# A change to a kernel

A Trainium2 kernel in Tile. Each change is traced through the code before it is run; then its result is given, and at the end why.

## The inputs

From the reference program:

~~~python
kernel_name = 'mk_pixart_seq_d2_seqx_r4_8dd993'
~~~

The reference program's inputs, by name, type and shape:

~~~text
x: float32 [16, 256, 256]
cond_1024: float32 [16, 256]
ctx_768: float32 [16, 256, 192]
L0_xcond_ln1_w: float32 [256]
L0_xcond_ln1_b: float32 [256]
L0_xcond_g1_w: float32 [256, 256]
L0_xcond_g1_b: float32 [256]
L0_xcond_b1_w: float32 [256, 256]
L0_xcond_b1_b: float32 [256]
L0_xcond_ln2_w: float32 [256]
L0_xcond_ln2_b: float32 [256]
L0_xcond_g2_w: float32 [256, 256]
L0_xcond_g2_b: float32 [256]
L0_xcond_b2_w: float32 [256, 256]
L0_xcond_b2_b: float32 [256]
L0_xcond_sa_wq: float32 [256, 1024]
L0_xcond_sa_wkv: float32 [256, 2048]
L0_xcond_sa_wo: float32 [1024, 256]
L0_xcond_sa_bo: float32 [256]
L0_xcond_ca_lnc_w: float32 [192]
L0_xcond_ca_lnc_b: float32 [192]
L0_xcond_ca_wq: float32 [256, 1024]
L0_xcond_ca_wkv: float32 [192, 2048]
L0_xcond_ca_wo: float32 [1024, 256]
L0_xcond_ca_bo: float32 [256]
L0_xcond_ff_w1: float32 [256, 1024]
L0_xcond_ff_b1: float32 [1024]
L0_xcond_ff_w2: float32 [1024, 256]
L0_xcond_ff_b2: float32 [256]
L1_xcond_ln1_w: float32 [256]
L1_xcond_ln1_b: float32 [256]
L1_xcond_ln2_w: float32 [256]
L1_xcond_ln2_b: float32 [256]
L1_xcond_ln3_w: float32 [256]
L1_xcond_ln3_b: float32 [256]
L1_xcond_Wqkv: float32 [256, 768]
L1_xcond_bqkv: float32 [768]
L1_xcond_Wos: float32 [256, 256]
L1_xcond_bos: float32 [256]
L1_xcond_Wq: float32 [256, 256]
L1_xcond_bq: float32 [256]
L1_xcond_Wk: float32 [192, 256]
L1_xcond_bk: float32 [256]
L1_xcond_Wv: float32 [192, 256]
L1_xcond_bv: float32 [256]
L1_xcond_Woc: float32 [256, 256]
L1_xcond_boc: float32 [256]
L1_xcond_W1: float32 [256, 1024]
L1_xcond_b1: float32 [1024]
L1_xcond_W2: float32 [1024, 256]
L1_xcond_b2: float32 [256]
L1_xcond_Wmod: float32 [256, 1536]
L1_xcond_bmod: float32 [1536]
~~~

## The kernel

This version passes the check below. Parts that the changes do not touch are left out, as marked.

~~~python
from contextlib import ExitStack
import numpy as np
import concourse.bass as bass
import concourse.tile as tile
from concourse import mybir
from concourse.masks import make_identity
from concourse._compat import with_exitstack
F32 = mybir.dt.float32
I32 = mybir.dt.int32
AF = mybir.ActivationFunctionType
ALU = mybir.AluOpType
AX = mybir.AxisListType
P = 128
N = 256
D = 256
DC = 192
CW = 96
# ... lines 18 to 20 left out
KC = D // P
SUM_HIGH = 1e15
# ... lines 23 to 26 left out
    ("L0_xcond_ln2_w", D, P), ("L0_xcond_ln2_b", D, P), ("L0_xcond_g2_b", D, P), ("L0_xcond_b2_b", D, P),
    ("L0_xcond_ff_b1", 4 * D, P), ("L0_xcond_ca_lnc_w", D, P), ("L0_xcond_ca_lnc_b", D, P),
    ("L1_xcond_ln1_w", D, P), ("L1_xcond_ln1_b", D, P), ("L1_xcond_ln2_w", D, P), ("L1_xcond_ln2_b", D, P),
    ("L1_xcond_ln3_w", D, P), ("L1_xcond_ln3_b", D, P), ("L1_xcond_bmod", 6 * D, P), ("L1_xcond_b1", 4 * D, P),
    ("L1_xcond_bqkv", 2 * D, P), ("L1_xcond_bq", D, P), ("L1_xcond_bk", D, P),
]
@with_exitstack
# ... lines 34 to 40 stand in the diff
    work = ctx.enter_context(tc.tile_pool(name="work", bufs=2))
    stat = ctx.enter_context(tc.tile_pool(name="stat", bufs=4))
    psum = ctx.enter_context(tc.tile_pool(name="psum", bufs=1, space=bass.MemoryType.PSUM))
    banks = psum.tile([P, 8, 512], F32, name="banks")
    def bank(i, *inner):
        flat = banks[:, i, :]
# ... lines 47 to 60 stand in the diff
    }))
    ident = work.tile([P, P], F32, tag="ctx", name="ident")
    make_identity(nc, ident)
    neg_half = const.tile([P, NT], F32, name="neg_half")
    nc.gpsimd.memset(neg_half, -0.5)
    ones = const.tile([P, 1], F32, name="ones")
    nc.gpsimd.memset(ones, 1.0)
    fold = const.tile([P, 32], F32, name="fold")
    mask = const.tile([P, 6], F32, name="mask")
    rope = const.tile([P, 2, N], F32, name="rope")
    dram = ctx.enter_context(tc.tile_pool(name="dram", bufs=1, space=bass.MemoryType.DRAM))
    sums_seen = dram.tile([4 * NB, 4, 4, N], F32, name="sums_seen")
# ... lines 73 to 76 left out
    rows = work.tile([n_rows, P], F32, tag="m0", name="rows")
    cols = const.tile([P, n_rows], F32, name="cols")
    def column(name, c):
        r, _, w = row_of[name]
        return cols[0:w, r + c : r + c + 1]
# ... lines 82 to 86 left out
    cond = work.tile([NB, D], F32, tag="m1", name="cond")
# ... lines 88 to 95 left out
        for _ in range(n):
# ... lines 97 to 99 left out
    def condition():
# ... lines 101 to 111 left out
        pr = bank(4, n_rows)
# ... lines 113 to 115 left out
        w = wpool.tile([P, KC, 2, D], F32, tag="mod", name=f"mod_{name}", bufs=1)
# ... lines 117 to 123 left out
        addend = stat.tile([P, KC, NB], F32, tag="add", name=f"add_{name}", bufs=4)
# ... lines 125 to 143 left out
    def modulation_turned(name, at, w, *vectors):
# ... lines 145 to 150 left out
        flat = work.tile([32, 2 * D], F32, tag="m0", name=f"flat_{name}")
        nc.gpsimd.memset(flat, 0.0)
        nc.scalar.copy(flat[0:NB], pm)
        blocks = work.tile([32, 2 * KC, 4, 32], F32, tag="m1", name=f"blocks_{name}")
# ... lines 155 to 168 left out
        at = 2 * (i - 1) * D
# ... lines 170 to 176 left out
    def chunked(src, p=P):
# ... lines 178 to 182 left out
    def wtile(shape, tag, name, bufs=1):
        return wpool.tile(shape, F32, tag=tag, name=name, bufs=bufs)
    def load_layer0_attention(kind, part, between=None):
        halves = [slice(i * 512, (i + 1) * 512) for i in range(4)]
        wkv_src = chunked(a[f"{kind}_wkv"])
        w = {}
        if part in ("first", "last"):
            i = ("first", "last").index(part)
            wk, wq = (wtile([P, 2, 512], f"w{n}{i}", f"w{n}{i}_{kind}") for n in "kq")
# ... lines 192 to 197 left out
            w["wv"] = wtile([P, 2, H * 64], "wv", f"wv_{kind}")
# ... lines 199 to 208 left out
        w = wtile([P, KC, 3 * D], "wv", "wqkv_b")
# ... lines 210 to 216 left out
    def load_layer1_cross(part):
        if part != "early":
            return {}
        wqk = wtile([P, 2, 2, D], "wk0", "wqk_c")
        nc.sync.dma_start(out=wqk[:, 0], in_=chunked(a["L1_xcond_Wq"]))
        nc.sync.dma_start(out=wqk[:, 1], in_=chunked(a["Wk_filled"]))
        wv = wtile([P, 2, D], "wk1", "wv_c")
# ... lines 224 to 230 left out
    def load_ffn(w1n, w2n, b1n, b2n, key, part):
        if part in ("first", "last"):
            i = ("first", "last").index(part)
            w1 = wtile([P, KC, 2 * D], f"wq{i}", f"w1{i}_{key}")
# ... lines 235 to 242 left out
    def zero_values():
        for i in range(2):
            wide_v.append(work.tile([P, NT, 8, 64], F32, tag="v", name=f"wide_v{i}"))
# ... lines 246 to 298 left out
    def fetched_context(turned, name):
        raw = work.tile([P, 2, N], F32, tag="fetched", name=f"fetched_{name}")
        for g in range(4):
            tail = 4 + g % 2
            nc.sync.dma_start(
                out=raw[32 * g : 32 * g + 32],
# ... lines 305 to 312 stand in the diff
    ctx_tiles = {}
    def load_ctx(job):
        b, key = job["b"], job["key"]
        if job["layer"] == 0:
            t = work.tile([P, NT, DC], F32, tag="ctx", name=f"ctx_{key}")
            nc.sync.dma_start(out=t, in_=a["ctx_768"][b].rearrange("(t p) d -> p t d", p=P))
# ... lines 319 to 322 left out
    def prepare_moments(job):
        job["moments"] = moments(xs[job["b"]], job["key"])
    def prepare_norm(job):
        job["turned"] = turn(normalized(xs[job["b"]], job.pop("moments"), D, job["key"]), 4, job["key"])
        add_bias(job)
    def add_bias(job):
        x = xs[job["b"]]
        for t in range(NT):
            nc.gpsimd.tensor_tensor(x[:, t, :], x[:, t, :], job["phase"]["w"]["bo"], ALU.add)
    def context_moments(job):
        if job["cross"] and job["layer"] == 0:
            job["cmoments"] = moments(ctx_tiles[job["key"]], f"c{job['key']}")
    def prepare_context(job):
        if job["cross"] and job["layer"] == 0:
            key = job["key"]
            found = job.pop("cmoments")
            job["cturned"] = turn_context(normalized(ctx_tiles.pop(key), found, DC, f"c{key}"), f"c{key}")
    def prepare_fetch(job):
        job["hraw"] = fetched(job.pop("turned"), 4, job["key"])
        if "cturned" in job:
            job["craw"] = fetched_context(job.pop("cturned"), f"c{job['key']}")
# ... lines 344 to 353 stand in the diff
        elif job["layer"] == 0:
            job["kT"] = affine(
                job.pop("craw"), P,
                lambda c: column("L0_xcond_ca_lnc_w", c), lambda c: column("L0_xcond_ca_lnc_b", c),
                "cT", f"cT_{key}",
            )
    def layer0_values(job):
        w, key, kT = job["phase"]["w"], job["key"], job["kT"]
        job["v"] = work.tile([P, NT, H * 64], F32, tag="v", name=f"v_{key}")
        halves = [slice(half * 512, (half + 1) * 512) for half in range(2)]
        places = [[bank(6 - 2 * t + half, 512) for half in range(2)] for t in range(NT)]
        for t in range(NT):
            for pv, cut in zip(places[t], halves):
                for k in range(1 if job["cross"] else 2):
                    product(pv, kT[:, k, t * P : (t + 1) * P], w["wv"][:, k, cut], k == 0, k == 1)
        for t in range(NT if job["cross"] else 0):
            for g in range(2):
                for half, (pv, cut) in enumerate(zip(places[t], halves)):
                    r, m = slice(64 * half, 64 * half + 64), slice(64 * g, 64 * g + 64)
                    nc.tensor.matmul(
                        pv[m], kT[r, 1, t * P + 64 * g : t * P + 64 * g + 64], w["wv"][r, 1, cut],
                        start=False, stop=True,
                    )
        for t in range(NT):
            for pv, cut in zip(places[t], halves):
                nc.scalar.copy(job["v"][:, t, cut], pv)
    def layer1_values(job, at, t):
        w, kT = job["phase"]["w"], job["kT"]
        if t == 0:
            if not wide_v:
                zero_values()
            job["v"] = wide_v[job["index"] % 2]
        pv = bank(at, NT, D)[:, t, :]
        for k in range(2):
            product(pv, kT[:, k, t * P : (t + 1) * P], w["wv"][:, k, :], k == 0, k == 1)
        nc.vector.tensor_tensor(
            job["v"][:, t].rearrange("p q (r e) -> p q r e", e=16)[:, :, 0:4:3, :],
            pv.rearrange("p (q r e) -> p q r e", r=2, e=16),
            w["bv"].rearrange("p (q r e) -> p q r e", r=2, e=16), ALU.add,
        )
# ... lines 394 to 402 left out
    def stage_rotary(job, u, half, first_bank):
        w, key, cross = job["phase"]["w"], job["key"], job["cross"]
        at = (2 * (u % 2) + half) * P
# ... lines 406 to 426 left out
    def stage_a(job, c, at):
        w, key = job["phase"]["w"], job["key"]
        cut = slice(c * P, (c + 1) * P)
        pq = bank(at, 2, N)
        for s, (wt, src) in enumerate(((w["wq"], job["hT"]), (w["wk"], job["kT"]))):
            for k in range(2):
                product(pq[:, s, :], wt[:, k, cut], src[:, k, :], k == 0, k == 1)
        q = work.tile([P, N], F32, tag="ctx", name=f"q_{key}_{c}")
        nc.vector.tensor_scalar(q, pq[:, 0, :], w["bq"](c), None, ALU.add)
        k1 = work.tile([P, 2, N], F32, tag=("both", "squares")[c], name=f"k_{key}_{c}", bufs=1)
        nc.vector.scalar_tensor_tensor(
            k1, pq[:, 1:2, :].to_broadcast([P, 2, N]), w["bk"](c),
            mask[:, 0:2].rearrange("p (e o) -> p e o", o=1).to_broadcast([P, 2, N]), ALU.add, ALU.mult,
        )
        for e in range(2):
            job["qk"][2 * c + e] = (q, k1[:, e, :])
    def stage_s(job, u, at):
        key = job["key"]
        pair = job["qk"].pop(u)
# ... lines 446 to 459 left out
        for p in range(2):
            pr = work.tile([P, 2, NT, N], F32, tag="pr", name=f"pr_{key}_{u}_{p}", bufs=4)
            sc = banks[:, at + 2 * p : at + 2 * p + 2, :].rearrange("p h (t n) -> p h t n", n=N)
            parts = 2 if job["layer"] == 1 and u % 2 == 0 and p == 0 else 1
            for i in range(parts):
                one = slice(i, i + 1) if parts == 2 else slice(0, 2)
# ... lines 466 to 468 left out
    def stage_t(job, u, p):
        pr = job["pr"][u][p]
        if p == 0:
            job["both"] = work.tile([P, 4, N], F32, tag="both", name=f"both_{job['key']}_{u}", bufs=1)
        nc.vector.tensor_tensor(job["both"][:, 2 * p : 2 * p + 2, :], pr[:, :, 0, :], pr[:, :, 1, :], ALU.add)
    def stage_turn(job, u):
        job["squares"] = work.tile([P, 32, 32], F32, tag="squares", name=f"squares_{job['key']}_{u}", bufs=1)
# ... lines 476 to 482 left out
    def sum_up(job, at):
        key = job["key"]
        total = bank(at, 32)
        product(total, job.pop("rows").rearrange("p u b -> p (u b)"), fold, True, True)
        r = stat.tile([P, 32], F32, tag="inv32", name=f"inv_{key}", bufs=2)
        nc.vector.reciprocal(r, total)
        n = seen[0]
        seen[0] += 1
        nc.sync.dma_start(out=sums_seen[n].rearrange("u h (b i) -> (u h b) i", i=32), in_=r)
        spread = job["spread"] = work.tile([P, 4, N], F32, tag="spread", name=f"spread_{key}", bufs=1)
        for h in range(4):
            nc.sync.dma_start(
                out=spread[32 * h : 32 * h + 32], in_=sums_seen[n][:, h, :].partition_broadcast(32)
            )
    def scale(job):
        spread = job.pop("spread")
        for u in range(4):
            part = job["raw"][u]
            nc.gpsimd.tensor_tensor(part, part, spread[:, u : u + 1, :].to_broadcast([P, 2, N]), ALU.mult)
            job["parts"].append(part)
    def layer0_sums(job, u, at):
        key, v, prs = job["key"], job["v"], job["pr"].pop(u)
        o = bank(at, 2, N)
        for half in range(2):
            for t in range(NT):
                for h in range(4):
                    col = (4 * u + h) * 64 + 32 * half
                    nc.tensor.matmul(
                        o[32 * h : 32 * h + 32, half, :], v[:, t, col : col + 32], prs[h // 2][:, h % 2, t, :],
                        start=(t == 0), stop=(t == NT - 1),
                    )
        if u % 2 == 0:
            job["halves"].append(work.tile([P, 4, N], F32, tag="part", name=f"raw_{key}_{u}", bufs=4))
        raw = job["halves"][-1][:, 2 * (u % 2) : 2 * (u % 2) + 2, :]
        nc.scalar.copy(raw, o)
        job["raw"].append(raw)
    def layer1_sums(job, c, e, at):
        key, v, prs = job["key"], job["v"], job["pr"].pop(2 * c + e)
        o = bank(at, N)
        for t in range(NT):
            for h in range(4):
                nc.tensor.matmul(
                    o[32 * h : 32 * h + 32], v[:, t, 4 * c + h, 32 * e : 32 * e + 32],
# ... lines 526 to 532 stand in the diff
            nc.scalar.activation(raw, o, AF.Copy, scale=mask[:, 0:1])
        else:
            nc.vector.scalar_tensor_tensor(raw, o, mask[:, 1:2], raw, ALU.mult, ALU.add)
        eighth = mask[:, 4 - 2 * e + c : 5 - 2 * e + c]
        if c == 0 and e == 0:
            nc.scalar.activation(sums, o, AF.Copy, scale=eighth)
        else:
            nc.vector.scalar_tensor_tensor(sums, o, eighth, sums, ALU.mult, ALU.add)
    seen = [0]
    def normalize(job):
        key, r = job["key"], job.pop("sums")
        nc.vector.reciprocal(r, r)
        n = seen[0]
        seen[0] += 1
        for h in range(4):
            nc.sync.dma_start(out=sums_seen[n, h], in_=r[32 * h : 32 * h + 32 : 8, :])
        part = job["parts"][0]
        spread = work.tile([P, 4, N], F32, tag="spread", name=f"spread_{key}", bufs=1)
# ... lines 551 to 571 stand in the diff
        folded = ph["folded"] = {2: b[0][0], 5: b[1][1]}
        for m, x, y, op in ((1, b[0][0], b[1][1], ALU.add), (3, b[0][1], b[1][1], ALU.subtract),
                            (4, b[1][0], b[0][0], ALU.subtract), (6, b[0][0], b[0][1], ALU.add),
                            (7, b[1][0], b[1][1], ALU.add)):
            if ph["kind"] == "attn":
                folded[m] = wtile([P, 4, P], "folded", f"folded_w_{m}", 5)
            elif m == 7:
                folded[m] = work.tile([P, 4, P], F32, tag="cT", name=f"folded_w_{m}")
            else:
                folded[m] = work.tile([P, 4, P], F32, tag="qk", name=f"folded_w_{m}", bufs=4)
            (nc.gpsimd if ph["kind"] == "attn" else nc.vector).tensor_tensor(folded[m], x, y, op)
    def fold_inner(job, eng, *which):
        a = [[job["halves"][k][:, :, t * P : (t + 1) * P] for k in range(2)] for t in range(2)]
        folded = job.setdefault("folded", {3: a[0][0], 4: a[1][1]})
        sums = {5: (a[0][0], a[0][1], ALU.add), 2: (a[1][0], a[1][1], ALU.add), 1: (a[0][0], a[1][1], ALU.add),
                7: (a[0][1], a[1][1], ALU.subtract), 6: (a[1][0], a[0][0], ALU.subtract)}
# ... lines 588 to 600 stand in the diff
        outer = blocks[:, 0:4:3, :]
        nc.vector.tensor_tensor(outer, outer, first[:, 0:2, :], ALU.subtract)
        nc.vector.tensor_tensor(blocks[:, 1:3, :], first[:, 0:2, :], blocks[:, 1:3, :], ALU.add)
        square = x.rearrange("p t (n i) -> p t n i", i=P)
# ... lines 605 to 611 stand in the diff
    def finish(job, at, tiles=(0, 1)):
        b, key, w = job["b"], job["key"], job["phase"]["w"]
        wt = w["wo"]
        n = 2 * len(job["parts"])
        py = bank(at, NT, D)
        for t in tiles:
            for c in range(n):
                product(
                    py[:, t, :], job["parts"][c // 2][:, c % 2, t * P : (t + 1) * P], wt[:, c, :],
                    c == 0, c == n - 1,
                )
        if tiles[-1] == 0:
            return
# ... lines 625 to 642 stand in the diff
        total = const.tile([1, 1], F32, name="total")
        nc.vector.tensor_tensor(total, both[:, 0:1], both[:, 1:2], ALU.add)
        nc.vector.tensor_scalar(flag, total, -1.0, 2.0 * P, ALU.mult, ALU.add)
    phases = [
        {"layer": 0, "kind": "attn", "cross": False, "load": lambda part: load_layer0_attention("sa", part, load_first),
         "mod_load": lambda: layer0_modulation(1, lambda: load_x(0))},
        {"layer": 0, "kind": "attn", "cross": True, "load": lambda part: load_layer0_attention("ca", part), "mod_load": None},
        {"layer": 0, "kind": "ffn", "cross": False, "mod_load": lambda: layer0_modulation(2),
         "load": lambda part: load_ffn("L0_xcond_ff_w1", "L0_xcond_ff_w2", "L0_xcond_ff_b1", "L0_xcond_ff_b2", "a", part)},
        {"layer": 1, "kind": "attn", "cross": False, "load": load_layer1_self, "mod_load": lambda: layer1_modulation(1)},
        {"layer": 1, "kind": "attn", "cross": True, "load": load_layer1_cross, "mod_load": lambda: layer1_modulation(2)},
        {"layer": 1, "kind": "ffn", "cross": False, "mod_load": lambda: layer1_modulation(3),
         "load": lambda part: load_ffn("L1_xcond_W1", "L1_xcond_W2", "L1_xcond_b1", "L1_xcond_b2", "b", part)},
    ]
    def load_first():
# ... lines 658 to 661 left out
        for dst, name in ((fold, "fold"), (mask, "mask")):
            nc.sync.dma_start(out=dst, in_=a[name])
    def load_phase(p, part):
        ph = phases[p]
        if part == "early" and ph["layer"] == 0 and p > 0:
            ph["make_mod"] = ph["mod_load"]() if ph["mod_load"] else lambda at: phases[p - 1]["mod"]
        ph.setdefault("w", {}).update(ph["load"](part))
    jobs, steps = [], []
    for p, ph in enumerate(phases):
# ... lines 671 to 676 left out
    def attention(i, layer):
        if i < len(steps):
            j, s = steps[i]
            if jobs[j]["kind"] == "attn" and jobs[j]["layer"] == layer:
                return jobs[j], s
        return None
    def scores(i):
# ... lines 684 to 690 left out
        then = attention(i + 1, 0)
# ... lines 692 to 699 left out
    for part in ("first", "last", "early"):
# ... lines 701 to 703 left out
    pr = condition()
# ... lines 705 to 707 left out
    xh = normalized(xs[0], found, D, "first")
    phases[0]["mod"] = phases[0]["make_mod"](3)
    for c in range(KC):
        for t in range(NT):
            nc.tensor.transpose(
                jobs[0]["hraw"][:, c, t * P : (t + 1) * P], xh[:, t, c * P : (c + 1) * P], ident
            )
    idle_products(3)
    prepare_input(jobs[0])
    for e in range(2):
        for half in range(2):
            rotary((jobs[0], 0), e, half)
        if e == 0:
            prepare_moments(jobs[1])
    layer0_values(jobs[0])
    scores(0)
    prepare_norm(jobs[1])
    prepare_fetch(jobs[1])
    add_bias(jobs[0])
    prepare_moments(jobs[2])
    prepare_norm(jobs[2])
    prepare_input(jobs[1])
    for i, (j, s) in enumerate(steps):
        job = jobs[j]
# ... lines 732 to 743 stand in the diff
                    load_phase(job["p"] + 1, part)
        leaving = layer0 and not ffn and job["b"] == NB - 1
        if layer0 and not ffn and job["b"] == NB - 2 and s == 1:
            load_phase(job["p"] + 1, "values")
        if leaving and s == 0:
# ... lines 749 to 802 stand in the diff
            rotary(then, 0, 0)
            stage_t(job, 2 * s + 1, 0)
            rotary(then, 0, 1)
            if late is not None and s == 1 and then:
                fold_inner(late, nc.gpsimd, 7, 6)
            if late is not None and s == 0:
                sum_up(late, 6)
            if make_mod:
                make_mod["mod"] = make_mod["make_mod"](6)
            stage_t(job, 2 * s + 1, 1)
            rotary(then, 1, 0)
            rotary(then, 1, 1)
            if leaving and s == 0:
                load_phase(job["p"] + 1, "last")
            for e in range(2):
                layer0_sums(job, 2 * s + e, 4 + e if then else e)
            stage_reduce(job, 2 * s)
            stage_turn(job, 2 * s + 1)
# ... lines 821 to 827 stand in the diff
                scale(late)
                if nxt["kind"] == "attn":
                    fold_inner(late, nc.gpsimd, 5, 2, 1)
            if nxt["kind"] == "attn" and s == 0:
                layer0_values(nxt)
            if s == 0:
                prepare_moments(third)
                context_moments(third)
                prepare_fetch(after)
            else:
# ... lines 838 to 843 stand in the diff
            then = attention(i + 1, 1)
            at = 4 * s
            if s == 0:
                prepare_fetch(after)
            if then:
                stage_a(then[0], then[1], at)
            for e in range(2):
                layer1_sums(job, s, e, at + 2 + e)
                if s == 1:
                    finish(prev, at + 1, (e,))
                elif nxt["kind"] == "attn":
                    layer1_values(nxt, at + 1, e)
            if s == 0 and prev["kind"] == "attn":
                normalize(prev)
            if s == 0:
                prepare_moments(third)
# ... lines 860 to 872 stand in the diff
    NB = a["x"].shape[0]
    assert NB >= 2
    const = ctx.enter_context(tc.tile_pool(name="const", bufs=1))
    resid = ctx.enter_context(tc.tile_pool(name="resid", bufs=1))
    wpool = ctx.enter_context(tc.tile_pool(name="wpool", bufs=2))
    work = ctx.enter_context(tc.tile_pool(name="work", bufs=2))
    stat = ctx.enter_context(tc.tile_pool(name="stat", bufs=4))
    psum = ctx.enter_context(tc.tile_pool(name="psum", bufs=3, space=bass.MemoryType.PSUM))
# ... lines 881 to 883 left out
    def evacuate(dst, src):
        flip[0] ^= 1
        if flip[0]:
            nc.scalar.copy(dst, src)
        else:
            nc.vector.tensor_copy(dst, src)
    ident = const.tile([P, P], F32, name="ident")
    make_identity(nc, ident)
    swap = const.tile([P, P], F32, name="swap")
# ... lines 893 to 916 left out
        for key, src in (
            ("q1", a["L1_xcond_bqkv"][0:D]), ("k1", a["L1_xcond_bqkv"][D : 2 * D]),
            ("q2", a["L1_xcond_bq"]), ("k2", a["L1_xcond_bk"]),
        ):
# ... lines 921 to 925 left out
    def column(name, c):
        r, _, w = row_of[name]
        return cols[0:w, r + c : r + c + 1]
# ... lines 929 to 938 left out
    for s, src in enumerate((cond, silu)):
# ... lines 940 to 942 left out
    pr = ps([P, n_rows], "p_rows")
# ... lines 944 to 946 left out
        w = wpool.tile([P, KC, 2, D], F32, tag="mod", name=f"mod_{name}", bufs=1)
# ... lines 948 to 950 left out
    def modulation(name, which, w, ln_w, ln_b, shift_b, scale_b):
# ... lines 952 to 961 left out
        for m in range(KC):
            one = stat.tile([P, NB], F32, tag="one", name=f"one_{name}_{m}")
# ... lines 964 to 976 left out
        at = 2 * (i - 1) * D
# ... lines 978 to 991 left out
    def chunked(src, p=P):
# ... lines 993 to 997 left out
    def wtile(shape, tag, name):
        return wpool.tile(shape, F32, tag=tag, name=name)
    def load_layer0_attention(kind):
# ... lines 1001 to 1005 left out
        for half in range(2):
            cut = slice(half * 512, (half + 1) * 512)
            nc.sync.dma_start(out=wq[:, :, cut], in_=chunked(a[pre + "wq"])[:, :, cut])
            nc.sync.dma_start(out=wkv[:, :, cut], in_=chunked(a[pre + "wkv"], kp)[:, :, cut])
            cut = slice(1024 + half * 512, 1024 + (half + 1) * 512)
# ... lines 1011 to 1045 left out
    def load_ffn(w1n, w2n, b1n, b2n, key):
        w1 = wtile([P, KC, 4 * D], "wq", f"w1_{key}")
# ... lines 1048 to 1068 left out
    def transposed(src, cw, name):
        pt = ps([cw, 2, N], f"p_{name}")
# ... lines 1071 to 1076 left out
    def affine(pt, cw, scale, bias, tag, name):
        dst = work.tile([cw, 2, N], F32, tag=tag, name=name)
        nc.scalar.activation(dst[:, 0, :], pt[:, 0, :], AF.Identity, bias=bias(0), scale=scale(0))
        nc.vector.tensor_scalar(dst[:, 1, :], pt[:, 1, :], scale(1), bias(1), ALU.mult, ALU.add)
        return dst
# ... lines 1082 to 1085 left out
        ctx_tiles[job["key"]] = t
    def prepare(job):
        b, key, w = job["b"], job["key"], job["phase"]["w"]
# ... lines 1089 to 1099 left out
        if job["cross"]:
            kp = CW
            src = ctx_tiles.pop(key)
            if job["layer"] == 0:
                pt = transposed(normalized(src, DC, f"c{key}"), CW, f"cT_{key}")
# ... lines 1105 to 1138 left out
        w, key = job["phase"]["w"], job["key"]
        pq = ps([P, 2, N], f"p_qk_{key}_{chunk}")
        for s, (wt, src) in enumerate(((w["wq"], job["hT"]), (w["wk"], job["kT"]))):
# ... lines 1142 to 1147 left out
    def stage_a(job, u):
        key = job["key"]
        if job["layer"] == 0:
            pq = project(job, u)
            plain = work.tile([P, 2, N], F32, tag="plain", name=f"plain_{key}_{u}")
            nc.scalar.copy(plain, pq)
            pw = ps([P, 2, N], f"p_sw_{key}_{u}")
            nc.tensor.matmul(pw, swap, plain, start=True, stop=True)
            turned = work.tile([P, 2, N], F32, tag="turned", name=f"turned_{key}_{u}")
            nc.gpsimd.tensor_tensor(turned, plain, rope[:, 0], ALU.mult)
            qk = work.tile([P, 2, N], F32, tag="qk", name=f"qk_{key}_{u}", bufs=4)
            nc.vector.tensor_tensor(qk, pw, rope[:, 1], ALU.mult)
            nc.gpsimd.tensor_tensor(qk, qk, turned, ALU.add)
            job["qk"][u] = (qk, 0, 64)
        elif u % 2 == 0:
            chunk = u // 2
            qb, kb = (head_rows[n] + chunk for n in job["phase"]["w"]["bias"])
            pq = project(job, chunk)
            qk = work.tile([P, 2, N], F32, tag="qk", name=f"qk_{key}_{u}", bufs=4)
            nc.vector.tensor_scalar(qk[:, 0, :], pq[:, 0, :], cols[:, qb : qb + 1], 0.25, ALU.add, ALU.mult)
            nc.scalar.activation(qk[:, 1, :], pq[:, 1, :], AF.Identity, bias=cols[:, kb : kb + 1])
            job["qk"][u] = (qk, 0, 16)
            job["qk"][u + 1] = (qk, 64, 16)
    def stage_s(job, u):
        key = job["key"]
        qk, at, hd = job["qk"].pop(u)
        step = 64 if job["layer"] == 0 else 32
        pr = work.tile([P, 2, NT, N], F32, tag="pr", name=f"pr_{key}_{u}", bufs=3)
# ... lines 1176 to 1194 left out
    def stage_t(job, u):
        key = job["key"]
        pr, inv = job["soft"].pop(u)
        prTs = []
        for j in range(2):
            pt = psum.tile([P, 2, N], F32, tag="t", name=f"p_t_{key}_{u}_{j}", bufs=2)
# ... lines 1201 to 1209 left out
    def stage_o(job, u):
        key = job["key"]
# ... lines 1212 to 1225 left out
        if u % units == 0:
            job["o"].append(work.tile([P, NT, 2 * units * hd], F32, tag="o", name=f"o_{key}_{u}", bufs=3))
        dst = job["o"][-1][:, :, (u % units) * 2 * hd : (u % units + 1) * 2 * hd]
# ... lines 1229 to 1233 left out
        b, key = job["b"], job["key"]
        py = ps([P, NT, D], f"p_y_{key}")
# ... lines 1236 to 1242 left out
    def finish_attention(job):
        key = job["key"]
        n = 8 if job["layer"] == 0 else 2
        parts = []
        for i in range(n // 2):
            src = job["o"][i // 2][:, :, (i % 2) * 2 * P : (i % 2 + 1) * 2 * P]
            oT = work.tile([P, 2, N], F32, tag="part", name=f"oT_{key}_{i}", bufs=6)
# ... lines 1250 to 1252 left out
    def ffn_hidden(job, u):
        w, key = job["phase"]["w"], job["key"]
        ph = ps([P, 2, N], f"p_h_{key}_{u}")
        g = work.tile([P, 2, N], F32, tag="part", name=f"g_{key}_{u}", bufs=6)
        for c in range(2):
            for k in range(KC):
                nc.tensor.matmul(
                    ph[:, c, :], w["w1"][:, k, (2 * u + c) * P : (2 * u + c + 1) * P], job["hT"][:, k, :],
                    start=(k == 0), stop=(k == KC - 1),
                )
        for c in range(2):
            nc.scalar.activation(g[:, c, :], ph[:, c, :], AF.Gelu, bias=column(w["b1"], 2 * u + c))
        job["parts"].append(g)
    def finish(job):
        if job["kind"] == "ffn":
            add_to_x(job, job["parts"], job["phase"]["w"]["w2"], 8)
        else:
            finish_attention(job)
        if job["last"]:
            nc.sync.dma_start(out=out[job["b"]].rearrange("(t p) d -> p t d", p=P), in_=xs[job["b"]])
    phases = [
# ... lines 1274 to 1283 left out
    def load_phase(p):
        ph = phases[p]
        make_mod = ph["mod_load"]() if ph["mod_load"] else None
        ph["w"] = ph["load"]()
        ph["mod"] = make_mod() if make_mod else phases[p - 1]["mod"]
    jobs, units = [], []
    for p, ph in enumerate(phases):
# ... lines 1291 to 1296 left out
    def ahead(i, stage):
# ... lines 1298 to 1316 left out
        job = jobs[j]
# ... lines 1318 to 1364 left out
def kernel(**inputs):
# ... lines 1366 to 1369 left out
    for kind in ("sa", "ca"):
# ... lines 1371 to 1384 left out
    with tile.TileContext(nc) as tc:
        with tc.tile_pool(name="verdict", bufs=1) as verdict:
# ... lines 1387 to 1392 left out
~~~

## The check

Each version is built for the chip and then run in the instruction-level simulator with its race detector on. The run must end, and the outputs must be finite and agree with the reference within bounds. A version can fail by a data race, a semaphore race, a deadlock, NaN or inf, wrong values, a read of memory that it has not written, or a refusal by the build. The simulator fills memory that was never written with NaN and refuses most reads of bytes that still belong to an earlier tile. Tile gives a tile its slot at its first write; tiles of one tag take their slots in the order in which the code first writes them, while other ready work may be reordered; a deadlock over slots is found when the kernel is built.

## Change 1, to the kernel above

~~~diff
--- before.py
+++ after.py
@@ -34,7 +34,7 @@
 def fast(ctx: ExitStack, tc: tile.TileContext, a: dict, out: bass.AP, flag):
     nc = tc.nc
     NB = a["x"].shape[0]
-    assert NB >= 11
+    assert NB >= 8 and NB % 2 == 0
     const = ctx.enter_context(tc.tile_pool(name="const", bufs=1))
     resid = ctx.enter_context(tc.tile_pool(name="resid", bufs=1))
     wpool = ctx.enter_context(tc.tile_pool(name="wpool", bufs=2))
@@ -47,14 +47,10 @@
         if len(inner) == 1:
             return flat[:, 0 : inner[0]]
         return flat[:, 0 : inner[0] * inner[1]].rearrange("p (a n) -> p a n", n=inner[1])
-    turn_of_ffn = [1]
-    def next_bank():
-        turn_of_ffn[0] = (turn_of_ffn[0] + 1) % 8
-        return turn_of_ffn[0]
-    def product(out, lhsT, rhs, start, stop):
+    def product(out, lhsT, rhs, start, stop, read_between=False):
         for g in range(4):
             cut = slice(32 * g, 32 * g + 32)
-            nc.tensor.matmul(out[cut], lhsT[:, cut], rhs, start=start, stop=stop)
+            nc.tensor.matmul(out[cut], lhsT[:, cut], rhs, start=start, stop=stop, skip_group_check=read_between)
     ctx.enter_context(tc.manual_schedule(engines={
         mybir.EngineType.PE, mybir.EngineType.DVE, mybir.EngineType.Activation, mybir.EngineType.Pool,
         mybir.EngineType.SP,
@@ -305,8 +301,8 @@
                 in_=turned[:, g : tail + 1 : tail - g].rearrange("i m t a j -> i m (t a j)"),
             )
         return raw
-    def affine(pt, cw, scale, bias, tag, name, eng=nc.gpsimd):
-        dst = work.tile([cw, 2, N], F32, tag=tag, name=name)
+    def affine(pt, cw, scale, bias, tag, name, eng=nc.gpsimd, into=None):
+        dst = work.tile([cw, 2, N], F32, tag=tag, name=name) if into is None else into
         nc.scalar.activation(dst[:, 0, :], pt[:, 0, :], AF.Identity, bias=bias(0), scale=scale(0))
         eng.tensor_scalar(dst[:, 1, :], pt[:, 1, :], scale(1), bias(1), ALU.mult, ALU.add)
         return dst
@@ -344,10 +340,17 @@
     def prepare_input(job):
         b, key = job["b"], job["key"]
         factor, addend = job["phase"]["mod"]
+        into = None
+        if job["kind"] == "ffn":
+            if b % 2 == 0:
+                job["pair"] = work.tile([P, KC, 2, N], F32, tag="v", name=f"hT_{key}")
+            else:
+                job["pair"] = jobs[job["index"] - 1]["pair"]
+            into = job["pair"][:, :, b % 2, :]
         job["hT"] = hT = affine(
             job.pop("hraw"), P,
             lambda c: factor[:, c, b : b + 1], lambda c: addend[:, c, b : b + 1], "hT", f"hT_{key}",
-            nc.vector if b == 0 and job["p"] == 0 else nc.gpsimd,
+            nc.vector if b == 0 and job["p"] == 0 else nc.gpsimd, into,
         )
         if not job["cross"]:
             job["kT"] = hT
@@ -526,7 +529,7 @@
                     prs[h // 2][:, h % 2, t, :], start=(t == 0), stop=(t == NT - 1),
                 )
         if c == 0 and e == 0:
-            job["parts"].append(work.tile([P, 4, N], F32, tag="part", name=f"oT_{key}", bufs=4)[:, 0:2, :])
+            job["parts"].append(work.tile([P, 2, N], F32, tag=f"m{job['b'] % 2}", name=f"oT_{key}"))
             job["sums"] = work.tile([P, N], F32, tag="inv", name=f"sums_{key}")
         raw, sums = job["parts"][0][:, c, :], job["sums"]
         if e == 0:
@@ -551,21 +554,111 @@
         for c in range(2):
             nc.vector.stream_shuffle(spread[:, c, :], r, [16 + 8 * c] * 16 + [8 * c] * 16)
             nc.gpsimd.tensor_tensor(part[:, c, :], part[:, c, :], spread[:, c, :], ALU.mult)
-    def ffn_hidden(job, u):
-        w, key = job["phase"]["w"], job["key"]
-        ph = bank(next_bank(), 2, N)
-        if u % 2 == 0:
-            job["halves"].append(work.tile([P, 4, N], F32, tag="part", name=f"g_{key}_{u}", bufs=4))
-        g = job["halves"][-1][:, 2 * (u % 2) : 2 * (u % 2) + 2, :]
-        for c in range(2):
-            for k in range(KC):
+    def split_weights(ph):
+        w = ph["w"]
+        a = [[w[f"w1{j}"][:, k, :] for k in range(2)] for j in range(2)]
+        if ph["layer"] == 0:
+            s12, s34 = wtile([P, 2, 512], "wk0", "split_a0"), wtile([P, 2, 512], "wk1", "split_a1")
+        else:
+            both = wtile([P, 4, 512], "wv", "split_b")
+            s12, s34 = both[:, 0:2], both[:, 2:4]
+        s1, s2, s3, s4 = ph["split"] = s12[:, 0], s12[:, 1], s34[:, 0], s34[:, 1]
+        nc.gpsimd.tensor_tensor(s1, a[1][0], a[1][1], ALU.add)
+        nc.gpsimd.tensor_tensor(s2, s1, a[0][0], ALU.subtract)
+        nc.gpsimd.tensor_tensor(s3, a[0][0], a[1][0], ALU.subtract)
+        nc.gpsimd.tensor_tensor(s4, a[0][1], s2, ALU.subtract)
+    def input_blocks(job):
+        return [[job["pair"][:, k, :, t * P : (t + 1) * P] for t in range(2)] for k in range(2)]
+    def split_input(job, part):
+        b = input_blocks(job)
+        t = work.tile([P, 2, 2, P], F32, tag="m1", name=f"split_{job['key']}_{part}")
+        job.setdefault("split", []).extend((t[:, 0], t[:, 1]))
+        t1, t2, *_ = job["split"]
+        if part == 0:
+            nc.gpsimd.tensor_tensor(t1, b[0][1], b[0][0], ALU.subtract)
+            nc.gpsimd.tensor_tensor(t2, b[1][1], t1, ALU.subtract)
+        else:
+            nc.gpsimd.tensor_tensor(t[:, 0], b[1][1], b[0][1], ALU.subtract)
+            nc.gpsimd.tensor_tensor(t[:, 1], b[1][0], t2, ALU.subtract)
+    def gelu(job, j, cut, src=None):
+        dst = job["halves"][j]
+        for i in range(4):
+            nc.scalar.activation(
+                dst[:, i, cut], dst[:, i, cut] if src is None else src[:, i, :], AF.Gelu,
+                bias=column(job["phase"]["w"]["b1"], 4 * j + i),
+            )
+    every_token, first_half, second_half = slice(0, N), slice(0, P), slice(P, N)
+    def ffn_hidden(job, q):
+        key, ph, mate = job["key"], job["phase"], jobs[job["index"] + 1]
+        a = [[ph["w"][f"w1{j}"][:, k, :] for k in range(2)] for j in range(2)]
+        b = input_blocks(job)
+        s1, s2, s3, s4 = ph["split"]
+        odd = job["b"] // 2 % 2
+        before = jobs[job["index"] - 1]
+        pending = (jobs[job["index"] - 2], before) if before["kind"] == "ffn" else None
+        main, other, side = (2 + 2 * odd, 4 - 2 * odd, 6)
+        def flat(at):
+            return banks[:, at : at + 2, :].rearrange("p b (i n) -> p (b i) n", i=2)
+        def parted(at):
+            return banks[:, at : at + 2, :].rearrange("p b (i e n) -> p (b i) e n", i=2, e=2)
+        def block(at, left, right, start):
+            for i in range(4):
                 product(
-                    ph[:, c, :], w[f"w1{u // 2}"][:, k, (2 * (u % 2) + c) * P : (2 * (u % 2) + c + 1) * P], job["hT"][:, k, :],
-                    k == 0, k == KC - 1,
+                    banks[:, at + i // 2, i % 2 * N : i % 2 * N + N].rearrange("p (e n) -> p e n", e=2),
+                    left[:, i * P : (i + 1) * P], right, start and i % 2 == 0, True, True,
                 )
-        for c in range(2):
-            nc.scalar.activation(g[:, c, :], ph[:, c, :], AF.Gelu, bias=column(w["b1"], 2 * u + c))
-        job["parts"].append(g)
+        def join(j, t, at, kept):
+            for e, one in enumerate((job, mate)):
+                for half in range(len(kept)):
+                    n = 4 // len(kept)
+                    nc.vector.tensor_tensor(
+                        one["halves"][j][:, n * half : n * half + n, t * P : (t + 1) * P],
+                        parted(at)[:, n * half : n * half + n, e, :], kept[half][:, :, e, :], ALU.add,
+                    )
+        def kept(tag, n):
+            t = work.tile([P, 4, 2, P], F32, tag=tag, name=f"kept_{key}_{n}", bufs=1)
+            nc.scalar.copy(t.rearrange("p i e n -> p i (e n)"), flat(main))
+            return [t]
+        if q == 0:
+            for one in (job, mate):
+                one["halves"] = [
+                    work.tile([P, 4, N], F32, tag=("pr", "part")[odd], name=f"g_{one['key']}_{j}", bufs=4)
+                    for j in range(2)
+                ]
+            block(main, a[0][0], b[0][0], True)
+            first = kept("both", 0)
+            block(side, s1, job["split"][0], True)
+            block(other, a[0][1], b[1][0], True)
+            join(0, 0, other, first)
+            if pending:
+                gelu(pending[0], 0, every_token)
+        elif q == 1:
+            block(main, s2, job["split"][1], False)
+            job["second"] = kept("squares", 1)
+            if pending:
+                gelu(pending[1], 0, every_token)
+        elif q == 3:
+            block(main, s3, job["split"][2], False)
+            third = []
+            for half in range(2):
+                t = work.tile([P, 2, 2, P], F32, tag="m0", name=f"kept_{key}_2{half}")
+                nc.scalar.copy(
+                    t.rearrange("p i e n -> p i (e n)"), flat(main)[:, 2 * half : 2 * half + 2, :]
+                )
+                third.append(t)
+            join(1, 1, side, third)
+            for one in (job, mate):
+                gelu(one, 1, second_half)
+        elif q == 5:
+            block(side, s4, b[1][1], False)
+            join(0, 1, side, job.pop("second"))
+        elif q == 6:
+            block(main, a[1][1], job["split"][3], False)
+            for e, one in enumerate((job, mate)):
+                if mate is jobs[-1]:
+                    gelu(one, 0, every_token)
+                gelu(one, 1, first_half, parted(main)[:, :, e, :])
+                one["parts"] = [h[:, 2 * i : 2 * i + 2, :] for h in one["halves"] for i in range(2)]
     def fold_weights(ph):
         w = ph["w"]["wo"]
         b = [[w[:, 4 * k : 4 * k + 4, n * P : (n + 1) * P] for n in range(2)] for k in range(2)]
@@ -588,13 +681,12 @@
         for m in which:
             folded[m] = work.tile([P, 4, P], F32, tag="folded", name=f"folded_{job['key']}_{m}", bufs=5)
             eng.tensor_tensor(folded[m], *sums[m])
-    def finish_folded(job, at):
+    def finish_folded(job, at, order):
         x, weights, hidden = xs[job["b"]], job["phase"]["folded"], job.pop("folded")
-        hurry = len(at) == 3
-        first, second, third = (bank(i, 4, P) for i in (at if hurry else (*at, at[1])))
+        first, second = (bank(i, 4, P) for i in at)
         places = {5: first[:, 0], 2: first[:, 1], 4: first[:, 2], 3: first[:, 3],
-                  1: third[:, 0], 7: second[:, 1], 6: second[:, 2]}
-        for m in (3, 6, 4, 5, 2, 1, 7) if hurry else places:
+                  1: second[:, 0], 7: second[:, 1], 6: second[:, 2]}
+        for m in order:
             for c in range(4):
                 product(places[m], hidden[m][:, c, :], weights[m][:, c, :], c == 0, c == 3)
         blocks = x.rearrange("p t (n i) -> p (t n) i", i=P)
@@ -605,7 +697,7 @@
         nc.vector.tensor_tensor(
             square, first[:, 2:4, :].unsqueeze(1).to_broadcast([P, 2, 2, P]), square, ALU.add
         )
-        nc.vector.tensor_tensor(outer, third[:, 0:1, :].to_broadcast([P, 2, P]), outer, ALU.add)
+        nc.vector.tensor_tensor(outer, second[:, 0:1, :].to_broadcast([P, 2, P]), outer, ALU.add)
         nc.vector.tensor_tensor(outer, second[:, 1:3, :], outer, ALU.add)
         if job["last"]:
             nc.sync.dma_start(out=out[job["b"]].rearrange("(t p) d -> p t d", p=P), in_=x)
@@ -625,18 +717,25 @@
         nc.vector.tensor_tensor(xs[b], py, xs[b], ALU.add)
     within = const.tile([P, 2], F32, name="within")
     def look_outside():
-        worst = const.tile([P, 2], F32, name="worst")
-        every = wtile([P, 4 * NB * 16 * N // P], "wv", "every")
-        nc.sync.dma_start(out=every, in_=sums_seen.rearrange("(p n) h r q -> p (n h r q)", p=4 * NB)
-                          .rearrange("p (s m) -> (p s) m", s=P // (4 * NB)))
+        worst = const.tile([P, 4], F32, name="worst")
+        m = 4 * NB * 16 * N // P // 2
+        seen_rows = sums_seen.rearrange("(p n) h r q -> p (n h r q)", p=4 * NB).rearrange(
+            "p (s m) -> (p s) m", s=P // (4 * NB)
+        )
+        every = [wtile([P, m], f"wk{i}", f"every{i}") for i in range(2)]
+        for i in range(2):
+            nc.sync.dma_start(out=every[i], in_=seen_rows[:, i * m : (i + 1) * m])
         return worst, every
     def judge(worst, every):
-        nc.vector.tensor_reduce(worst[:, 0:1], every, AX.X, ALU.add)
-        nc.vector.tensor_reduce(worst[:, 1:2], every, AX.X, ALU.min)
+        for i in range(2):
+            nc.vector.tensor_reduce(worst[:, i : i + 1], every[i], AX.X, ALU.add)
+            nc.vector.tensor_reduce(worst[:, 2 + i : 3 + i], every[i], AX.X, ALU.min)
+        nc.vector.tensor_tensor(worst[:, 0:1], worst[:, 0:1], worst[:, 1:2], ALU.add)
+        nc.vector.tensor_tensor(worst[:, 2:3], worst[:, 2:3], worst[:, 3:4], ALU.min)
         nc.vector.tensor_scalar(within[:, 0:1], worst[:, 0:1], SUM_HIGH, None, ALU.is_le)
-        nc.vector.tensor_scalar(within[:, 1:2], worst[:, 1:2], 1.0 / SUM_HIGH, None, ALU.is_ge)
+        nc.vector.tensor_scalar(within[:, 1:2], worst[:, 2:3], 1.0 / SUM_HIGH, None, ALU.is_ge)
     def count_outside():
-        pw = bank(next_bank(), 2)[0:1]
+        pw = bank(7, 2)[0:1]
         nc.tensor.matmul(pw, ones, within, start=True, stop=True)
         both = const.tile([1, 2], F32, name="both")
         nc.vector.tensor_copy(both, pw)
@@ -732,12 +831,12 @@
         ffn, layer0 = job["kind"] == "ffn", job["layer"] == 0
         prev = jobs[j - 1] if j else None
         nxt, after, third = (jobs[j + n] if j + n < len(jobs) else None for n in (1, 2, 3))
-        late = prev if not ffn else jobs[j - 2] if prev["kind"] == "ffn" else None
+        late = prev if not ffn else jobs[j - 3] if job["b"] == 2 else None
         if late is not None and (late["kind"] == "ffn" or late["layer"] == 1):
             late = None
         make_mod = None
         more = job["p"] + 1 < len(phases)
-        if s == 1 and job["b"] == (3 if ffn else 1) and more:
+        if s == 1 and job["b"] == (5 if ffn else 1) and more:
             load_phase(job["p"] + 1, "early")
             if job["layer"] == 1:
                 for part in ("first", "last"):
@@ -749,54 +848,67 @@
             load_phase(job["p"] + 1, "first")
         if layer0 and not ffn and s == 1 and job["b"] == 2:
             make_mod = phases[job["p"] + 1]
-        if ffn and layer0 and job["b"] in (2, 5, 8):
-            at = phases[3 + job["b"] // 3]
+        if ffn and layer0 and job["b"] in (2, 4, 6):
+            at = phases[2 + job["b"] // 2]
             if s == 0:
                 at["make_mod"] = at["mod_load"]()
-            if s == 3:
+            if s == 2:
                 make_mod = at
-        if ffn and layer0 and job["b"] in (3, 6, 9) and s == 3:
-            at = phases[2 + job["b"] // 3]
+        if ffn and layer0 and job["b"] in (3, 5, 7) and s == 3:
+            at = phases[2 + job["b"] // 2]
             at["mod"] = at["mod"]()
         for job_ahead, layer in ((third, 0), (after, 1)):
             if s == 0 and job_ahead is not None and job_ahead["cross"] and job_ahead["layer"] == layer:
                 load_ctx(job_ahead)
         if ffn:
-            ffn_hidden(job, s)
-            if s == 1 and prev["kind"] == "attn" and layer0:
-                sum_up(prev, next_bank())
-            if s == 2 and prev["kind"] == "attn" and not layer0:
-                finish(prev, next_bank())
-            if prev["kind"] == "ffn":
-                if s == 0:
-                    fold_inner(prev, nc.vector, 5, 2, 1, 7, 6)
-                if s == 2:
-                    finish_folded(prev, (next_bank(), next_bank()))
-            then = attention(i + 2, 1)
-            if s == 2 and then:
-                stage_a(then[0], 0, next_bank())
-            if s == 0 and prev["kind"] == "attn" and prev["layer"] == 1:
-                normalize(prev)
-            if late is not None and s == 3:
-                finish(late, next_bank())
-            if s == 2 and then:
+            q = s + 4 * (job["b"] % 2)
+            one = job if q < 4 else prev
+            before = jobs[one["index"] - 1]
+            previous = before["kind"] == "ffn"
+            if q in (0, 4) and third is not None:
+                prepare_moments(third)
+            if q == 0 and after is not None or q == 3:
+                ahead = after if q == 0 else jobs[j + 3] if j + 3 < len(jobs) else None
+                if ahead is not None:
+                    prepare_fetch(ahead)
+            then = attention(i + 3, 1)
+            if q == 5 and then:
+                stage_a(then[0], 0, 3)
                 for t in range(NT):
-                    layer1_values(then[0], next_bank(), t)
+                    layer1_values(then[0], 2 - t, t)
+            ffn_hidden(one, q)
+            if previous:
+                if q in (0, 3):
+                    folding = jobs[one["index"] - (2 if q == 0 else 1)]
+                    fold_inner(folding, nc.vector, 2, 1, 6)
+                    fold_inner(folding, nc.gpsimd, 7, 5)
+                if q in (2, 4):
+                    finish_folded(jobs[one["index"] - (2 if q == 2 else 1)], (0, 1), (4, 3, 2, 5, 1, 6, 7))
+            else:
+                if q == 0 and before["layer"] == 1:
+                    normalize(before)
+                if q == 1 and layer0:
+                    sum_up(before, 0)
+                if q == 2 and not layer0:
+                    finish(before, 0)
+                if q == 3:
+                    fold_weights(job["phase"])
+            if late is not None and q == 1:
+                finish(late, 1)
             if make_mod:
-                make_mod["mod"] = make_mod["make_mod"](next_bank())
-            if s == 1 and after is not None:
-                prepare_fetch(after)
-            if s == 1 and third is not None:
-                prepare_moments(third)
+                make_mod["mod"] = make_mod["make_mod"](5 - 2 * (job["b"] // 2 % 2))
+            if q in (1, 5) and third is not None:
                 prepare_norm(third)
-            if s == 1 and prev["kind"] == "attn":
-                fold_weights(job["phase"])
-            if s == 3 and after is not None:
+            if q in (2, 4) and after is not None:
                 prepare_input(after)
-            if s == 3 and prev["kind"] == "attn" and layer0:
-                scale(prev)
+            if q in (5, 6) and nxt is not None and nxt["kind"] == "ffn":
+                split_input(nxt, q - 5)
+            if q == 6 and not previous and layer0:
+                scale(before)
         elif layer0:
             then = attention(i + 1, 0)
+            if leaving and s == 1 and nxt["kind"] == "ffn":
+                split_weights(nxt["phase"])
             stage_t(job, 2 * s, 0)
             stage_t(job, 2 * s, 1)
             stage_turn(job, 2 * s)
@@ -821,7 +933,7 @@
             stage_reduce(job, 2 * s + 1)
             if late is not None and s == 1:
                 if then:
-                    finish_folded(late, (4, 5))
+                    finish_folded(late, (4, 5), (5, 2, 4, 3, 1, 7, 6))
                 else:
                     finish(late, 7)
             if late is not None and s == 0:
@@ -838,6 +950,9 @@
                 prepare_norm(third)
                 prepare_context(third)
                 prepare_input(after)
+                if nxt["kind"] == "ffn":
+                    for part in range(2):
+                        split_input(nxt, part)
                 if job["b"] == 0:
                     fold_weights(job["phase"])
         else:
@@ -860,13 +975,25 @@
             else:
                 prepare_norm(third)
                 prepare_input(after)
+                if job["cross"] and job["b"] == 4:
+                    split_weights(phases[job["p"] + 1])
+                if nxt["kind"] == "ffn":
+                    for part in range(2):
+                        split_input(nxt, part)
+            if job["p"] == 3 and job["b"] == 0:
+                gelu(jobs[j - 1 - s], 0, every_token)
+            if job["p"] == 3 and job["b"] == 1 and s == 0:
+                finish(jobs[j - 3], at + 1)
         scores(i + 1)
-        if job["last"] and s == 0 and job["b"] in (2, 6):
-            seen_sums = look_outside() if job["b"] == 2 else count_outside()
-        if job["last"] and s == 3 and job["b"] == 3:
+        if job["last"] and s == 0 and job["b"] == 2:
+            seen_sums = look_outside()
+        if job["last"] and s == 2 and job["b"] == 5:
             judge(*seen_sums)
-    fold_inner(jobs[-1], nc.vector, 6, 5, 2, 1, 7)
-    finish_folded(jobs[-1], (1, 2, 3))
+        if job["last"] and s == 3 and job["b"] == 7:
+            count_outside()
+    for n in (2, 1):
+        fold_inner(jobs[-n], nc.vector, 2, 1, 6, 5, 7)
+        finish_folded(jobs[-n], (2 * n - 4 + 4 * (n == 1), 2 * n - 3 + 4 * (n == 1)), (4, 3, 2, 5, 1, 6, 7))
 @with_exitstack
 def general(ctx: ExitStack, tc: tile.TileContext, a: dict, out: bass.AP):
     nc = tc.nc
~~~

### Trace

1. The diff, hunk by hunk.
- `fast`: the assert becomes `NB >= 8 and NB % 2 == 0`; `product` passes `skip_group_check`; `next_bank` goes.
- `affine` gains `into`; `prepare_input` for ffn jobs writes halves of a shared `pair` [P, KC, 2, N], tag `v`.
- `layer1_sums`: `oT` moves from tag `part` (bufs=4) to `m{b % 2}`, [P, 2, N].
- `split_weights` (tags `wk0`, `wk1` or `wv`), `split_input` (tag `m1`, two tiles per pair), `gelu`, new `ffn_hidden` over pairs (banks 2 to 7; tags `pr`/`part`, `both`, `squares`, `m0`).
- `finish_folded`: two banks and an `order`.
- `look_outside`/`judge`: two tiles in `wk0`/`wk1`; `count_outside` uses bank 7.
- Main loop: new placements by `q = s + 4 * (b % 2)`; new calls of `split_weights`, `split_input`, `gelu`, `finish`; a new tail.

2. Algebra of `ffn_hidden`. With A = `a[j][k]`, B = `b[k][t]`: s1 = A10+A11, s2 = s1−A00, s3 = A00−A10, s4 = A01−s2; t1 = B01−B00, t2 = B11−t1, t3 = B11−B01, t4 = B10−t2. At q 0, main = A00·B00 is kept, other = A01·B10, and their join gives C00. At q 1, main += s2·t2 (kept as U2). At q 3, main += s3·t3, and with side = s1·t1 the join gives C11. At q 5, side += s4·B11, joined with U2, gives C01. At q 6, main += A11·t4 gives C10. These are Winograd's forms with the sign of t4 folded in, so the values are right.

3. Do two accumulations in one bank clear each other? `block` passes `start and i % 2 == 0`, so i = 0 clears the bank for its quadrant and i = 1 finds clear bits and overwrites columns 256 to 511. The Trainium skill's PSUM page says `first_mm` clears the whole 2 KiB bank on the written quadrants and a later matmul overwrites clear bits. Later blocks start with False on set bits and add. This closes.

4. Banks at the layer-0 ffn tail. Pair (6,7): `odd` = 6//2 % 2 = 1, main = 4,5, side = 6,7, other = 2,3, which is used only at q 0. At q 5, `stage_a` takes bank 3 and values take 2 and 1, while `finish_folded` took 0 and 1 at q 4. For a pair with odd = 0, `make_mod` takes bank 5 at q 2 after other was joined at q 0. No overlap is seen.

5. `every`: `P // (4 * NB)` needs 4·NB to divide 128, and the old assert wanted NB of at least 11, so NB = 16 or 32. For 16, m = 4·16·16·256/128/2 = 1024 floats, the size of `split_a0` in `wk0`. It fits at NB 16, and the last phase no longer uses `wqk_c` or `wv_c` at b = 2.

6. Tag `m1` is taken next. The pool is `tile_pool(name="work", bufs=2)`; `cond`, `blocks`, `split_…` and the odd-b `oT` name no bufs, so there are two slots. `split_input` uses one tile per part:
`t = work.tile([P, 2, 2, P], F32, tag="m1", ...)`.
Part 1 reads part 0: `nc.gpsimd.tensor_tensor(t[:, 1], b[1][0], t2, ALU.subtract)`, with t2 a view of part 0's tile.

7. A steady ffn pair: part 0 is last read by the product of q 1 (t2), part 1 by that of q 6 (`split[3]`). The next pair's part 0 at q 5 takes the first slot, and part 1 at q 6 is issued after that product and takes the second. This rotation works by itself. `blocks` at q 2 adds a third user whose last read lies in left-out lines.

8. Entry into the layer-1 ffn. The last layer-1 cross job has b = NB−1. NB is even by the new assert, so b is odd and its `oT` has tag `m1`. It is first written at s = 0, c = 0, e = 0 (`nc.scalar.activation(raw, o, AF.Copy, scale=mask[:, 0:1])`). At NB = 16 this is `oT` of b = 15. The earlier `m1` tile, b = 13's, ended with `finish(prev, at + 1, (e,))` at s = 1 of job b = 14, so its slot is free. Slot A holds `oT` of b = 15 and slot B is free.

9. The same job, s = 1, in the layer-1 else branch:
`if nxt["kind"] == "ffn": for part in range(2): split_input(nxt, part)`.
Part 0 takes slot B. Part 1's first write, `t[:, 0] = b[1][1] - b[0][1]` on Pool, needs a third slot. Can B be released? No: part 1's own second instruction reads t2 in B, and PE reads B at q 0 and q 1. So A must be released.

10. When is A released? `oT` of b = 15 is `job["parts"][0]`. It is read by `finish(before, 0)` at `q == 2 and not layer0`, after being scaled in `normalize(before)` at q == 0, since `before["layer"] == 1`. The scaling is
`nc.gpsimd.tensor_tensor(part[:, c, :], part[:, c, :], spread[:, c, :], ALU.mult)`,
a Pool instruction issued in the step after part 1's write.

11. Can the scaling go ahead of part 1? `tc.manual_schedule(engines={... Pool ...})` names Pool, so its stream follows the code. The Trainium skill's tensor-engine page describes Pool's queue as strict FIFO per core. Pool therefore stands at part 1's first write, waiting for A; A waits for `finish`; `finish` and the release both need the Pool scaling behind that write. This is a closed cycle, independent of timing and data.

12. Might `oT` have escaped to another tag? The old line used `part`, bufs=4, where no split tile competed. The new line is `tag=f"m{job['b'] % 2}"`; only an odd NB would leave the last job in `m0`, and the assert forbids that.

13. Layer-0 entry for comparison: the raw sums lie in `part`, so `split_input` there meets no live `oT` in `m1`. `split_weights` at leaving s = 1 writes `wk0`/`wk1` after the last rotary of that phase, at s = 0. Neither adds a fault.

14. Weighing: the algebra, accumulation bits and banks close. The slot cycle on `m1` at the last layer-1 cross job is certain on every schedule and is met at the build, before any value is computed. The `blocks` question of step 7 rests on unseen lines and is not needed. The forecast is a deadlock over slots.

Verdict before the run: it deadlocks (chance of passing: 5 in 100).

### Result

The version deadlocked.

~~~text
DeadlockException: Deadlock detected!
Tile split_5_0_1_31845 (needed by I-31846, InstTensorTensor from kernel.py::581) is waiting for a slot of tag 'm1' of pool 'work' (bufs=2); all of that tag's slots are held by oT_4_15_31715, split_5_0_0_31842.
If the tiles on a line above must be live at the same time, raise bufs= for their tag or give some of them another tag.
  line 1512, in kernel: with tile.TileContext(nc) as tc:
~~~

## Trying a fix

Steps 8 to 11 found this cycle. Tile split_5_0_1_31845 needs a slot of m1 (bufs=2), while oT_4_15_31715 and split_5_0_0_31842 hold both. The odd branch of tag=f"m{job['b'] % 2}" set it off; oT needs two slots in a tag free of split tiles.

~~~diff
--- before.py
+++ after.py
@@ -530,5 +530,5 @@
                 )
         if c == 0 and e == 0:
-            job["parts"].append(work.tile([P, 2, N], F32, tag=f"m{job['b'] % 2}", name=f"oT_{key}"))
+            job["parts"].append(work.tile([P, 2, N], F32, tag="m0", name=f"oT_{key}"))
             job["sums"] = work.tile([P, N], F32, tag="inv", name=f"sums_{key}")
         raw, sums = job["parts"][0][:, c, :], job["sums"]
~~~

With every oT in m0, both m1 slots serve the split tiles. An oT two jobs back ends with finish at the previous job's s == 1, so two m0 slots suffice. The last oT ends at q 2, before the kept tiles of q 3 take m0. All these tiles have 512 floats per partition, so no space is added. Left-out users of m0 and a later fault in the layer-1 ffn, which the build had not reached, remain risks. Chance of passing: 77 in 100.

The patched version passed the check.

The run confirms that with `oT` out of `m1` the build orders the program and the outputs agree; the patched version was not run on a chip. It tests the one edited line alone. The patch cures the fault: the two split tiles now have `m1` to themselves at the layer-1 entry. It gives up the parity split, so odd jobs' `oT` and the q 3 tiles share `m0`. The tag in `split_input` is another place where a mend could be made.

## Why change 1 failed

The rule, from the message and the code: tiles that live together need as many slots as there are tiles, and a slot cannot be freed while one of its readers, or an instruction that such a reader waits for, is held in a queue behind the waiting write. Here the last reader is the product in `finish` on PE, and it waits for the scaling that Pool holds. `manual_schedule` names Pool, so the scaling in `normalize` cannot move ahead. Before change 1, `oT` had its slots in `part` (bufs=4), and `split_input` did not exist, so no split tile competed with it.

On a chip. The build stops while the instructions are being ordered, so no program exists and nothing reaches a chip.

The trace in hindsight. The forecast was right, and steps 8 to 11 decided it. One step is false in part. Step 4 takes pair (6,7) for the layer-0 ffn tail, but `stage_a` at q 5 runs only in the last pair, which is (14,15) when b = 15 is the last; `odd` is 14 // 2 % 2 = 1 there too, so its bank numbers stand. Step 7 left the reads of `blocks` to left-out lines, and step 5 took NB as 16 or 32; the message fits NB = 16. The deadlock settles neither the banks nor the algebra, but the patched version's pass, which leaves both untouched, does for the simulator.

To carry over. When a change adds a tile to a tag or moves one there, count the tiles of that tag that are live together at each point, phase boundaries included, against its bufs. Where a write has to wait for a slot, check that neither the holder's readers nor anything they wait for stands behind that write in a queue or depends on it.
